# Four-layer block of linear attention, mixture of experts, softmax attention, feed-forward

A Trainium2 kernel in raw Bass, and a series of changes to it. Each change is traced through the code, then its result is given.

The kernel keeps `X` and the work areas in SBUF and takes every sequence through the layers `LA`, `MOE`, `SA` and `FFN`. Each engine has its own instruction stream, and `over_sequences` writes its steps: a few sequences with integer `i`, a `Fori` body of two steps with `i` in a register, and the last two sequences as integers again. In the `SA` layer `pe` writes scores into `SB_`, `dve` takes maxima, `act` takes exponentials into `pr`, `pool` normalises them, and `pe` transposes them through `PB` and multiplies by `V`. Meanwhile `pe`, `dve` and `pool` build the queries and keys of sequence `i + 1`. Counting semaphores such as `c_max`, `c_exp`, `c_rec`, `c_pn` and `c_t` order every hand-over, with wait values computed from the sequence and the quad number `n`.

## The inputs

The reference program's inputs, by name, type and shape:

~~~text
L0_attn_x: float32 [16, 256, 128]
L0_attn_W_qkv: float32 [384, 128]
L0_attn_W_out: float32 [128, 128]
L0_ffn_centroids: float32 [16, 128]
L0_ffn_expert_biases: float32 [16]
L0_ffn_Wr: float32 [16, 128, 128]
L0_ffn_br: float32 [16, 128]
L0_ffn_Ws: float32 [2, 128, 128]
L0_ffn_bs: float32 [2, 128]
L1_attn_ln_gamma: float32 [128]
L1_attn_ln_beta: float32 [128]
L1_attn_w_qkv: float32 [128, 3072]
L1_attn_w_out: float32 [1024, 128]
L1_ffn_w1_w: float32 [512, 128]
L1_ffn_w1_s: float32 [512]
L1_ffn_w2_w: float32 [512, 128]
L1_ffn_w2_s: float32 [512]
L1_ffn_h1_w: float32 [512, 512]
L1_ffn_h1_s: float32 [512]
L1_ffn_h2_w: float32 [512, 512]
L1_ffn_h2_s: float32 [512]
L1_ffn_w3_w: float32 [128, 512]
L1_ffn_w3_s: float32 [128]
~~~

## The kernel

This version passes the check below. Parts that the changes do not touch are left out, as marked.

~~~python
import concourse.bass as bass
from concourse import mybir
from contextlib import ExitStack
def block_kernel(nc, x, w, const, out):
    F32 = mybir.dt.float32
    F32R = mybir.dt.float32r
    U32 = mybir.dt.uint32
    ALU = mybir.AluOpType
    ACT = mybir.ActivationFunctionType
    AX = mybir.AxisListType
    P = 128
    SEQS, LEN, E = x.shape
    T = LEN // P
    EPS = 1e-5
    LA_GROUPS, LA_PER_GROUP, LA_D = 4, 4, 8
    LA_HEADS = LA_GROUPS * LA_PER_GROUP
    EXPERTS, PER_BANK = 16, 4
    UNITS_B = T * EXPERTS // PER_BANK
    HEADS, D = 16, 64
    PAIRS = HEADS // 2
    INNER = HEADS * D
    BLK = 512
    BLOCKS = 3 * INNER // BLK
    HALF = D // 2
    QUAD = P // HALF
    QUADS = HEADS // QUAD
    HID_T = 512 // P
    LAYERS = 4
    CHUNKS = 4
    CHUNK = SEQS * T // CHUNKS
    LA, MOE, SA, FFN = range(LAYERS)
    ctx = ExitStack()
    with ctx:
        def sb(name, shape, dt=F32):
            return ctx.enter_context(nc.sbuf_tensor(name, shape, dt))
        def sem(name):
            return ctx.enter_context(nc.semaphore(name))
        X = sb("X", [P, SEQS * T, E])
# ... lines 39 to 84 left out
            def carve(*shape):
                n = 1
                for s in shape:
                    n *= s
                a = work[:, top[0]:top[0] + n]
                top[0] += n
                assert top[0] <= size
                names = "abcde"[:len(shape)]
                if len(shape) > 1:
                    a = a.rearrange(f"p ({' '.join(names)}) -> p {' '.join(names)}",
                                    **{c: s for c, s in zip(names, shape)})
                return a
            return carve
        MOE_WORK, LA_WORK = 2900, 11900
        U = first_set.enter_context(nc.sbuf_tensor("U", [P, SEQS * T, E], F32))
        WrT = first_set.enter_context(nc.sbuf_tensor("WrT", [P, EXPERTS * E], F32))
        moe_work = first_set.enter_context(nc.sbuf_tensor("moe_work", [P, MOE_WORK], F32))
        la_work = first_set.enter_context(nc.sbuf_tensor("la_work", [P, LA_WORK], F32))
        w_qkv = first_set.enter_context(nc.sbuf_tensor("w_qkv", [P, 3 * INNER], F32))
        first_set.close()
        SECOND = (2 * (2 * PAIRS * LEN + T * INNER) + 3 * QUAD * T * LEN + 2 * PAIRS * LEN + 4 * BLK
                  + 3 * HEADS * T)
        MOE_END = SEQS * T * E + EXPERTS * E + MOE_WORK
        assert SECOND >= MOE_END + LA_WORK + 3 * INNER
        work2 = second_set.enter_context(nc.sbuf_tensor("work2", [P, SECOND], F32))
        w_hi = second_set.enter_context(nc.sbuf_tensor("w_hi", [P, 3 * INNER], F32R))
        w_lo = second_set.enter_context(nc.sbuf_tensor("w_lo", [P, 3 * INNER], F32R))
        sx_hi = second_set.enter_context(nc.sbuf_tensor("sx_hi", [P, 2, LEN], F32R))
        sx_lo = second_set.enter_context(nc.sbuf_tensor("sx_lo", [P, 2, LEN], F32R))
        second_set.close()
        THIRD = 2 * 2 * 2 * LEN + 3 * HID_T * LEN + 2 * T * E
        work3 = third_set.enter_context(nc.sbuf_tensor("work3", [P, THIRD], F32))
        def pair(name, *shape):
            return [third_set.enter_context(nc.sbuf_tensor(f"{name}_{part}", [P, *shape], F32R))
                    for part in ("hi", "lo")]
        h2S = pair("h2", HID_T, HID_T * P)
        hS, f1S = pair("fh", HID_T, LEN), pair("ff", HID_T, LEN)
        third_set.enter_context(nc.sbuf_tensor("gap", [P, SECOND - THIRD - 2 * (HID_T * HID_T * P + 2 * HID_T * LEN)],
# ... lines 123 to 131 left out
        bank = [ctx.enter_context(nc.psum_tensor(f"bank{b}", [P, BLK], F32)) for b in range(8)]
        Y = bank[0]
        Yt = Y[:, 0:T * E].rearrange("p (t e) -> p t e", t=T)
        NT = Y[:, 256:256 + LEN]
# ... lines 136 to 153 left out
        def reached(count):
            return max(count, 0) if isinstance(count, int) else count
        def at_most_all(count):
            return min(count, SEQS) if isinstance(count, int) else count
        def wait_apart(eng, s, value, held, held_value):
            if not isinstance(value, int):
                eng.lower_val(value)
            eng.wait_ge(held, held_value)
            eng.wait_ge(s, value)
        def i_is(i, *ns):
            return isinstance(i, int) and i in ns
        class Chain:
            def __init__(self, eng, s, per_step):
                self.eng, self.s, self.n = eng, s, per_step
            def begin(self, i):
                self.i, self.k = i, 0
            def mark(self, ins):
                ins.then_inc(self.s, 1)
                self.k += 1
            def need(self, back=0):
                self.eng.wait_ge(self.s, reached(self.i * self.n + self.k - back))
            def need_apart(self):
                wait_apart(self.eng, self.s, self.i * self.n + self.k, s_x[0], 16)
            def end(self):
                assert self.k == self.n, (self.k, self.n)
        def over_sequences(eng, step, peeled=2):
            for i in range(peeled):
                step(i, i % 2)
            with eng.Fori(peeled // 2, SEQS // 2 - 1) as j:
                for p in range(2):
                    step(eng.snap(j * 2 + p), p)
            step(SEQS - 2, 0)
            step(SEQS - 1, 1)
        def seq_tiles(buf, i):
            return buf[:, bass.ds(i * T, T), :] if not isinstance(i, int) else buf[:, i * T:(i + 1) * T, :]
        def tile_of(buf, i, t):
            return (buf[:, bass.ds(i * T + t, 1), :] if not isinstance(i, int)
                    else buf[:, i * T + t:i * T + t + 1, :])
        def seq_cols(buf, i):
            return buf[:, bass.ds(i * LEN, LEN)] if not isinstance(i, int) else buf[:, i * LEN:(i + 1) * LEN]
        POST = [0, 1, 1, 1, 1]
        PRE = [1, 1, 2, 1, 0]
        ROUNDS = [a + b for a, b in zip(POST, PRE)]
        def norm_vector(dve, r, ch, y_of, y_count=1, fine=False):
            def stats(src):
                for t in range(T):
                    ch.mark(nc.vector.bn_stats(stat[:, t, :], src(t)))
# ... lines 201 to 205 left out
            def post_stats(i, p):
                dve.wait_ge(y_ready[r - 1], (i + 1) * y_count)
                stats(lambda t: y_of(p)[:, t, :])
# ... lines 209 to 225 left out
                def both(i, p):
                    piece(i, p)
                    aggregate(i, p)
# ... lines 229 to 250 left out
        def norm_marks(r):
            return T * ROUNDS[r] + (T if PRE[r] == 2 else 0)
        def rstd_pool(pool, r, i, k):
            wait_apart(pool, n_stats[r], i * ROUNDS[r] + k + 1, s_nhalf, 1)
            nc.gpsimd.tensor_scalar(ve[:, :], mv[:, :, 1], EPS, None, ALU.add).then_inc(p_chain[r], 1)
            pool.wait_ge(p_chain[r], i * ROUNDS[r] + k + 1)
            nc.gpsimd.tensor_tensor(rstd[:, :], ve[:, :], nhalf[:, 0:T], ALU.pow).then_inc(n_rstd[r], 1)
        def residual_pool(pool, r, i):
            pool.wait_ge(n_yn[r], i + 1)
            xs = seq_tiles(X, i)
            nc.gpsimd.tensor_tensor(xs, xs, yn[:, :, :], ALU.add).then_inc(n_x[r], 1)
        def norm_pool(pool, r, i, k):
            rstd_pool(pool, r, i, k)
            if k == 0 and POST[r]:
                residual_pool(pool, r, i)
            if k == ROUNDS[r] - 1 and r == 1:
                pool.wait_ge(n_xn[r], i + 1)
                nc.gpsimd.tensor_copy(seq_tiles(U, i), xn[:, :, :]).then_inc(n_u[r], 1)
        def norm_tensor(pe, r, i, NT=NT):
            pe.wait_ge(n_xn[r], i + 1)
# ... lines 271 to 274 left out
        def norm_scalar(act, r, i, NT=NT):
            act.wait_ge(n_tp[r], i + 1)
            if r == 2:
                ins = nc.scalar.activation(seq_cols(XnT, i), NT, ACT.Identity, bias=gb[:, 1:2], scale=gb[:, 0:1])
            else:
                ins = nc.scalar.activation(seq_cols(XnT, i), NT, ACT.Copy)
            ins.then_inc(n_xnT[r], 1)
        def pool_xT(pool, l, i, p):
            last_use, per_seq = ((a_v, 1), (b_x, UNITS_B))[l]
            pool.wait_ge(last_use, reached(per_seq * (i - 1)))
            if l == MOE and i_is(i, 0, 1):
                pool.wait_ge(a_v, SEQS)
                pool.wait_ge(n_xnT[1], i + 1)
            nc.gpsimd.tensor_copy(xT[:, p, :], seq_cols(XnT, i)).then_inc(x_ready[l], 1)
        carve = carver(la_work, LA_WORK)
        VA = LA_D + 1
# ... lines 291 to 303 left out
        QKB, TB, NB = bank[1], bank[2], bank[3]
        KTB = TB[:, 256:256 + P]
        STB = TB[:, 256:256 + LA_HEADS * VA]
        SC = bank[4:8]
        N = NB[:, 0:T * LA_HEADS * VA]
        NH = N.rearrange("p (h c) -> p h c", c=VA)
# ... lines 310 to 316 left out
        UNITS_A = 2 * LA_GROUPS
# ... lines 318 to 368 left out
        def la_mask_vector(dve, i, g, t):
# ... lines 370 to 373 left out
            nc.vector.tensor_tensor(at[:, u % 4, :, :], SC[u % 4][:, :].rearrange("p (j l) -> p j l", j=LA_PER_GROUP),
                                    tri4, ALU.mult).then_inc(a_m, 1)
        def la_ktok_tensor(pe, i, p):
            pe.wait_ge(a_va, i + 1)
# ... lines 378 to 380 left out
        def la_ktok_scalar(act, i):
            act.wait_ge(a_kt, i + 1)
            act.wait_ge(a_sg, reached(i))
            nc.scalar.activation(ktok, KTB, ACT.Copy).then_inc(a_ktok, 1)
        def la_state_tensor(pe, i, p):
            pe.wait_ge(a_ktok, i + 1)
            nc.tensor.matmul(STB, ktok, va[:, p, 0, :], start=True, stop=True).then_inc(a_sg, 1)
# ... lines 388 to 427 left out
        def la_turn_scalar(act, i):
            act.wait_ge(a_ot, i + 1)
            act.wait_ge(y_ready[LA], reached(i))
            nc.scalar.activation(oT, TB[:, 0:LEN], ACT.Copy).then_inc(a_oT, 1)
        def la_out_tensor(pe, i):
            pe.wait_ge(a_oT, i + 1)
# ... lines 434 to 442 left out
        ZB = bank[4:8]
# ... lines 444 to 464 left out
        def first_rstd_pool(pool, c):
            pool.wait_ge(z_stats, c + 1)
            nc.gpsimd.tensor_scalar(zve[:, c % 2, :], zmv[:, c % 2, :, 1], EPS, None, ALU.add).then_inc(z_ve, 1)
            pool.wait_ge(z_ve, c + 1)
            if c >= 2:
# ... lines 470 to 486 left out
        LA_LAG = 2
# ... lines 488 to 503 left out
        RB, SHB = bank[1], bank[0]
        XB0, XB = bank[2:4], bank[4:8]
        def unit_bank(p, b, t):
            return XB[(p * (UNITS_B - T) + (b - 1) * T + t) % 4] if b else XB0[t]
# ... lines 508 to 512 left out
        ACCS = 1 + EXPERTS - PER_BANK + 1
        def added(i, e, t):
            return (i * ACCS + 1 + e - PER_BANK) * T + t + 1
# ... lines 516 to 528 left out
        MOE_ROUTER_MARKS, MOE_ROUTER_PARTS = 13, 8
        MOE_EXP_PART = 4
        def moe_router_vector(dve, ch, i, p, part):
# ... lines 532 to 541 left out
            elif part == 2:
                ch.need_apart()
                nc.vector.tensor_scalar(nm, t8[:, :, 0], -1.0, None, ALU.mult).then_inc(b_nm, 1)
                for t in range(T):
                    ch.mark(nc.vector.max_index(ix8[:, t, :], t8[:, t, :], zr[:, t, :]))
# ... lines 547 to 567 left out
        def moe_router_scalar(act, i, p):
            act.wait_ge(b_nm, i + 1)
            act.wait_ge(b_g, reached(i))
            for t in range(T):
                nc.scalar.activation(ez[:, t, :], zr[:, t, :], ACT.Exp, bias=nm[:, t:t + 1],
                                     accum_out=zs[:, t:t + 1])
            for t in range(T):
                ins = nc.scalar.activation(e2[:, t, :], t8[:, t, 0:2], ACT.Exp, bias=nm[:, t:t + 1])
            ins.then_inc(b_e, 1)
        def moe_gates_scalar(act, i, p):
            act.wait_ge(b_gt, i + 1)
            act.wait_ge(b_sh, reached(i - 1))
            nc.scalar.activation(gT[:, p, :], RB[0:EXPERTS, 256:256 + LEN], ACT.Copy).then_inc(b_gs, 1)
        def moe_shared_tensor(pe, i, p):
            pe.wait_ge(b_gs, i + 1)
# ... lines 583 to 607 left out
        def moe_expert_vector(dve, i, p, e):
            b, k = e // PER_BANK, e % PER_BANK
            for t in range(T):
# ... lines 611 to 613 left out
                nc.vector.scalar_tensor_tensor(
                    acc[:, p, t, :], unit_bank(p, b, t)[:, k * E:(k + 1) * E], gates[:, p, t, e:e + 1],
                    acc[:, p, t, :], ALU.mult, ALU.add).then_inc(b_acc, 1)
        def moe_block_scalar(act, i, p):
            for t in range(T):
                act.wait_ge(b_x, i * UNITS_B + t + 1)
                if t == 0:
                    act.wait_ge(b_tsum, reached(i))
                for e in range(PER_BANK):
                    ins = nc.scalar.activation(tmp[:, t, e, :], XB0[t][:, e * E:(e + 1) * E], ACT.Copy,
                                               scale=gates[:, p, t, e:e + 1])
                ins.then_inc(b_tmp, 1)
        def moe_block_pool(pool, i):
# ... lines 627 to 630 left out
            pool.wait_ge(b_acc, reached(i * T * ACCS))
            nc.gpsimd.tensor_tensor(tsum, tmp[:, :, 0, :], tmp[:, :, 1, :], ALU.add).then_inc(b_tsum, 1)
        def moe_end_vector(dve, i, p):
            dve.wait_ge(b_tsum, i + 1)
            dve.wait_ge(b_acc, (i + 1) * T * ACCS - T)
            nc.vector.tensor_tensor(acc[:, p, :, :], acc[:, p, :, :], tsum, ALU.add).then_inc(b_acc, T)
        MOE_SLOTS = ((("norm", 0), ("router", 0)), (("norm", 1), ("router", 1)), (("router", 2),),
# ... lines 638 to 644 left out
        oTs = carve(2, PAIRS, LEN)
        assert MOE_END <= 3 * QUAD * T * LEN + 2 * PAIRS * LEN
        nmax = carve(HEADS, T)
        psum_ = carve(HEADS, T)
        prec = carve(HEADS, T)
        V = carve(2, T, INNER)
        QT = carve(2, QUADS, 2 * LEN)
        KT = carve(2, QUADS, 2 * LEN)
        rc = carve(2, BLK)
        rs_ = carve(2, BLK)
        SB_, PB, VB, OB = bank[1:5], bank[5:7], bank[7], bank[0]
        UB_ = {"q": SB_[0], "k": SB_[1], "v": VB}
        c_s, c_max, c_exp, c_rec, c_pn, c_t, c_pta, c_ptv, c_v, c_oe, c_y = (
            sem(n) for n in ("c_s", "c_max", "c_exp", "c_rec", "c_pn", "c_t", "c_pta", "c_ptv", "c_v", "c_oe", "c_y"))
        c_whi, c_w, c_xhi, c_x = (sem(n) for n in ("c_whi", "c_w", "c_xhi", "c_x"))
        c_junit = sem("c_junit")
        c_jv = sem("c_jv")
        c_js = sem("c_js")
        c_rope = sem("c_rope")
        UNITS_S, ROPES, VS = 3 * QUADS, 2 * QUADS, QUADS
        KINDS = "vqk"
        def units_done(i, a, kind):
            return i * UNITS_S + 3 * a + KINDS.index(kind) + 1
        def ropes_done(i, a, kind):
            return i * ROPES + 2 * a + "qk".index(kind) + 1
        def sa_weights_pool(pool, part):
            for b in range(BLOCKS):
                c = slice(b * BLK, (b + 1) * BLK)
                if part == 0:
                    nc.gpsimd.tensor_copy(w_hi[:, c], w_qkv[:, c]).then_inc(c_whi, 1)
                else:
                    pool.wait_ge(c_whi, b + 1)
                    nc.gpsimd.tensor_tensor(w_lo[:, c], w_qkv[:, c], w_hi[:, c], ALU.subtract).then_inc(c_w, 1)
        def sa_input_pool(pool, i, p):
            pool.wait_ge(n_xnT[2], i + 1)
            pool.wait_ge(c_junit, reached(UNITS_S * (i - 1)))
            nc.gpsimd.tensor_copy(sx_hi[:, p, :], seq_cols(XnT, i)).then_inc(c_xhi, 1)
            wait_apart(pool, c_xhi, i + 1, s_nhalf, 1)
            nc.gpsimd.tensor_tensor(sx_lo[:, p, :], seq_cols(XnT, i), sx_hi[:, p, :], ALU.subtract).then_inc(c_x, 1)
        FIRST_BANKS = bank[1:8]
        FIRST_UNITS = [(a, kind) for a in range(QUADS) for kind in KINDS]
        def first_bank(a, kind):
            return FIRST_BANKS[(3 * a + KINDS.index(kind)) % len(FIRST_BANKS)]
        def sa_first_wait(pe, a, kind):
            k = 3 * a + KINDS.index(kind) - len(FIRST_BANKS)
            if k >= 0:
                a_, kind_ = k // 3, KINDS[k % 3]
# ... lines 692 to 695 left out
        def sa_unit_tensor(pe, i, p, a, kind, bank_):
            if a == 0 and kind == KINDS[0]:
                pe.wait_ge(c_x, i + 1)
            if kind == "v":
                t, b = a // 2, a % 2
                tokens, columns = slice(t * P, (t + 1) * P), slice(2 * INNER + b * BLK, 2 * INNER + (b + 1) * BLK)
                ins = split_product(bank_[:, :], (sx_hi[:, p, tokens], sx_lo[:, p, tokens]),
                                    (w_hi[:, columns], w_lo[:, columns]), True, True)
            else:
                for s in range(2):
                    c0 = "qk".index(kind) * INNER + (2 * a + s) * P
                    ins = split_product(bank_[:, s * LEN:(s + 1) * LEN], (w_hi[:, c0:c0 + P], w_lo[:, c0:c0 + P]),
                                        (sx_hi[:, p, :], sx_lo[:, p, :]), True, True)
            ins.then_inc(c_junit, 1)
        def sa_rope_vector(dve, i, a, kind, bank_, part):
            ru = 2 * a + "qk".index(kind)
            src = bank_[:, :].rearrange("p (s l) -> p s l", s=2)
            if part == 0:
                dve.wait_ge(c_junit, units_done(i, a, kind))
                dve.wait_ge(c_rope, reached(i * ROPES + ru - 1))
                table = rope_cos[:, :].rearrange("p (o l) -> p o l", o=1).to_broadcast([P, 2, LEN])
                dst = rc[:, ru % 2, :].rearrange("p (s l) -> p s l", s=2)
            else:
                src, table = src[:, ::-1, :], rope_sin[:, :, :]
                dst = rs_[:, ru % 2, :].rearrange("p (s l) -> p s l", s=2)
            if kind == "q":
                ins = nc.vector.scalar_tensor_tensor(dst, src, D ** -0.5, table, ALU.mult, ALU.mult)
            else:
                ins = nc.vector.tensor_tensor(dst, src, table, ALU.mult)
            if part == 1:
                ins.then_inc(c_jv, 1)
        def sa_rope_pool(pool, i, p, a, kind):
            ru = 2 * a + "qk".index(kind)
            pool.wait_ge(c_jv, ropes_done(i, a, kind))
            nc.gpsimd.tensor_tensor((QT if kind == "q" else KT)[:, p, a, :], rc[:, ru % 2, :], rs_[:, ru % 2, :],
                                    ALU.add).then_inc(c_rope, 1)
        def sa_v_scalar(act, i, p, a, bank_):
            act.wait_ge(c_junit, units_done(i, a, "v"))
            t, b = a // 2, a % 2
            nc.scalar.activation(V[:, p, t, b * BLK:(b + 1) * BLK], bank_[:, :], ACT.Copy).then_inc(c_js, 1)
        def sa_scores_tensor(pe, i, p, a):
            n = i * QUADS + a
            pe.wait_ge(c_rope, ropes_done(i, a, "k"))
            pe.wait_ge(c_exp, QUAD * n)
            for t in range(T):
                for s in range(2):
                    for j in range(QUAD):
# ... lines 743 to 746 left out
                        if t == T - 1 and s == 1:
                            ins.then_inc(c_s, 1)
        def sa_max_vector(dve, i, a, j):
            n = i * QUADS + a
            dve.wait_ge(c_s, QUAD * n + j + 1)
            nc.vector.tensor_reduce(nmax[:, QUAD * a + j, :], SB_[j][:, :].rearrange("p (t k) -> p t k", t=T),
                                    AX.X, ALU.max, negate=True).then_inc(c_max, 1)
        def sa_exp_scalar(act, i, a, j):
            n, h = i * QUADS + a, QUAD * a + j
            act.wait_ge(c_max, QUAD * n + j + 1)
            act.wait_ge(c_t, reached(QUAD * (n - 2) + j + 1))
            for t in range(T):
                ins = nc.scalar.activation(pr[:, a % 2, j, t, :], SB_[j][:, t * LEN:(t + 1) * LEN], ACT.Exp,
                                           bias=nmax[:, h, t:t + 1], accum_out=psum_[:, h, t:t + 1])
            ins.then_inc(c_exp, 1)
        def sa_rec_vector(dve, i, a, k):
            n, h = i * QUADS + a, QUAD * a + 2 * k
            dve.wait_ge(c_exp, QUAD * n + 2 * k + 2)
            nc.vector.reciprocal(prec[:, h:h + 2, :], psum_[:, h:h + 2, :]).then_inc(c_rec, 1)
        def sa_norm_pool(pool, i, a, j):
            n, h = i * QUADS + a, QUAD * a + j
            wait_apart(pool, c_rec, 2 * n + j // 2 + 1, s_nhalf, 1)
            for t in range(T):
                ins = nc.gpsimd.tensor_scalar(pr[:, a % 2, j, t, :], pr[:, a % 2, j, t, :], prec[:, h, t:t + 1], None,
                                              ALU.mult)
            ins.then_inc(c_pn, 1)
        def sa_turn_tensor(pe, i, a, j):
            n = i * QUADS + a
            pe.wait_ge(c_pn, QUAD * n + j + 1)
            if j < 2:
                pe.wait_ge(c_ptv, reached(2 * (n - 1) + j + 1))
            else:
                pe.wait_ge(c_pta, 2 * n + j - 1)
            for kt in range(T):
                for t in range(T):
                    ins = nc.tensor.transpose(PB[j % 2][:, kt * LEN + t * P:kt * LEN + (t + 1) * P],
                                              pr[:, a % 2, j, t, kt * P:(kt + 1) * P], ident[:, :])
            ins.then_inc(c_t, 1)
        def sa_turn_scalar(act, i, a, j):
            n = i * QUADS + a
            act.wait_ge(c_t, QUAD * n + j + 1)
            act.wait_ge(c_v, reached(2 * (n - 1) + 1))
            nc.scalar.activation(pT[:, j, :, :], PB[j % 2][:, :].rearrange("p (t q) -> p t q", t=T), ACT.Copy)\
                .then_inc(c_pta, 1)
        def sa_turn_vector(dve, i, a, j):
            n = i * QUADS + a
            dve.wait_ge(c_t, QUAD * n + j + 1)
            dve.wait_ge(c_v, reached(2 * (n - 1) + 2))
            nc.vector.tensor_copy(pT[:, j, :, :], PB[j % 2][:, :].rearrange("p (t q) -> p t q", t=T))\
                .then_inc(c_ptv, 1)
        def sa_pv_tensor(pe, i, p, a, k):
            n = i * QUADS + a
            pe.wait_ge(c_pta if k == 0 else c_ptv, 2 * n + 2)
            if k == 0:
                pe.wait_ge(c_oe, reached(n))
                if a == 0:
                    pe.wait_ge(c_js, VS * (i + 1))
            for kt in range(T):
                for e in range(2):
                    h = QUAD * a + 2 * k + e
                    ins = nc.tensor.matmul(OB[e * D:(e + 1) * D, k * LEN:(k + 1) * LEN], V[:, p, kt, h * D:(h + 1) * D],
                                           pT[:, 2 * k + e, kt, :], start=(kt == 0), stop=(kt == T - 1))
            ins.then_inc(c_v, 1)
        def sa_pv_scalar(act, i, p, a):
            act.wait_ge(c_v, 2 * (i * QUADS + a) + 2)
            nc.scalar.activation(oTs[:, p, 2 * a:2 * a + 2, :], OB[:, :].rearrange("p (q l) -> p q l", q=2), ACT.Copy)\
                .then_inc(c_oe, 1)
        def sa_out_tensor(pe, i, p, t, bank_):
            pe.wait_ge(c_oe, (i + 1) * QUADS)
            for q in range(PAIRS):
                ins = nc.tensor.matmul(bank_[:, 0:E], oTs[:, p, q, t * P:(t + 1) * P], w_out[:, q, :],
                                       start=(q == 0), stop=(q == PAIRS - 1))
            ins.then_inc(c_y, 1)
        def sa_out_scalar(act, i, t, bank_):
            act.wait_ge(c_y, T * i + t + 1)
            if t == 0:
                act.wait_ge(n_yn[3], reached(i))
            nc.scalar.activation(ysb[:, t, :], bank_[:, 0:E], ACT.Copy).then_inc(y_ready[SA], 1)
        SA_FIRST_PIECES = [(a, kind) for a in range(QUADS) for kind in "qk"][:ROUNDS[2] * 2]
        SA_FIRST_ROUNDS = SA_FIRST_PIECES[::2]
        SA_INPUT_SLOT = 1
        SA_PIECES = {3: (0, 1), 0: (1, 2), 1: (2, 2), 2: (3, 2)}
        SA_Y_SLOTS, SA_NT_SLOT = (1, 2), 3
        YB = SB_[2]
        def before(i, p, a):
            if a > 0:
                return i, p, a - 1
            return None if i_is(i, 0) else (i - 1, 1 - p, QUADS - 1)
        def behind(i, back):
            return None if isinstance(i, int) and i < back else i - back
# ... lines 837 to 843 left out
        GB, UB = (bank[1], bank[3]), (bank[2], bank[4])
        HB = bank[5:7]
# ... lines 846 to 852 left out
        def ffn_weights_scalar(act, pieces):
            for k in pieces:
                nc.scalar.activation(ffn_weights[k][1], ffn_weights[k][0], ACT.Copy).then_inc(d_whi, 1)
        def ffn_weights_vector(dve, pieces):
            for k in pieces:
                full, hi, lo = ffn_weights[k]
                dve.wait_ge(d_whi, k + 1)
                nc.vector.tensor_tensor(lo, full, hi, ALU.subtract).then_inc(d_w, 1)
        CHECK = wF.shape[1] // SEQS
        cube = work2[:, MOE_END:MOE_END + 2 * CHECK].rearrange("p (a c) -> p a c", a=2)
        d_square, d_cube, d_excess, d_checked, d_row, d_count, d_ternary = (
            sem(n) for n in ("d_square", "d_cube", "d_excess", "d_checked", "d_row", "d_count", "d_ternary"))
        def ffn_excess_pool(pool, i, p):
            if i_is(i, 0):
                pool.wait_ge(s_w[FFN], 16 * 7)
                pool.wait_ge(y_ready[LA], SEQS)
            part = wF[:, bass.ds(i * CHECK, CHECK)] if not isinstance(i, int) else wF[:, i * CHECK:(i + 1) * CHECK]
            wait_apart(pool, d_checked, reached(i - 1), s_nhalf, 1)
            nc.gpsimd.tensor_tensor(cube[:, p, :], part, part, ALU.mult).then_inc(d_square, 1)
            wait_apart(pool, d_square, i + 1, s_nhalf, 1)
            nc.gpsimd.tensor_tensor(cube[:, p, :], cube[:, p, :], part, ALU.mult).then_inc(d_cube, 1)
            wait_apart(pool, d_cube, i + 1, s_nhalf, 1)
            nc.gpsimd.tensor_tensor(cube[:, p, :], cube[:, p, :], part, ALU.subtract).then_inc(d_excess, 1)
        def ffn_excess_scalar(act, i, p):
            row = excess[:, bass.ds(i, 1)] if not isinstance(i, int) else excess[:, i:i + 1]
            act.wait_ge(d_excess, i + 1)
            nc.scalar.activation(cube[:, p, :], cube[:, p, :], ACT.Abs, accum_out=row).then_inc(d_checked, 1)
        def ffn_row_vector(dve):
            dve.wait_ge(d_checked, SEQS)
            nc.vector.tensor_reduce(ternary_row[:, :], excess[:, :], AX.X, ALU.add).then_inc(d_row, 1)
        def ffn_count_tensor(pe):
# ... lines 884 to 891 left out
        EARLY = 2 + HID_T
        EARLY_SLOTS = {0: (0, 1), 1: (2, 3), 2: (4, 5)}
        def ffn_input_vector(dve, i):
# ... lines 895 to 898 left out
            nc.vector.tensor_tensor(xS[1][:, :], seq_cols(XnT, i), xS[0][:, :], ALU.subtract).then_inc(d_x, 1)
        def ffn_split_vector(dve, i, m, full, parts, hi_done, done):
            b = slice(2 * m, 2 * m + 2)
            nc.vector.tensor_copy(parts[0][:, b, :], full[:, b, :]).then_inc(hi_done, 1)
            dve.wait_ge(hi_done, 2 * i + m + 1)
            nc.vector.tensor_tensor(parts[1][:, b, :], full[:, b, :], parts[0][:, b, :], ALU.subtract)\
# ... lines 905 to 924 left out
        def ffn_in_vector(dve, i):
            for m in range(2):
                dve.wait_ge(d_tanh, 2 * i + m + 1)
                dve.wait_ge(d_h, reached(2 * (i - 1) + m + 1))
                nc.vector.scalar_tensor_tensor(gg[:, m, :, :].rearrange("p k l -> p (k l)"),
                                               tg[:, m, :, :].rearrange("p k l -> p (k l)"), 1.0, GB[m][:, :],
                                               ALU.add, ALU.mult).then_inc(d_gg, 1)
                dve.wait_ge(d_gg, 2 * i + m + 1)
                dve.wait_ge(d_u, 2 * i + m + 1)
# ... lines 934 to 1003 left out
        def _(pool):
            nc.gpsimd.memset(nhalf[:, :], -0.5).then_inc(s_nhalf, 1)
            pool.wait_ge(s_nhalf, 1)
            for c in range(CHUNKS):
                first_rstd_pool(pool, c)
# ... lines 1009 to 1030 left out
            def moe_step(i, p):
                lag = not i_is(i, 0)
                if lag:
                    rstd_pool(pool, 2, i - 1, 0)
                    residual_pool(pool, 2, i - 1)
                    rstd_pool(pool, 2, i - 1, 1)
                moe_block_pool(pool, i)
                ffn_excess_pool(pool, i, p)
                if not i_is(i, SEQS - 2, SEQS - 1):
                    pool_xT(pool, MOE, i + 2, p)
                if lag:
                    rstd_pool(pool, 2, i - 1, 2)
# ... lines 1043 to 1051 left out
            def sa_step(i, p):
                more = not (i_is(i, SEQS - 1))
                for a in range(QUADS):
# ... lines 1055 to 1058 left out
                        residual_pool(pool, 3, two)
                    if a == 2 and two is not None:
                        rstd_pool(pool, 3, two, 1)
                    if a == SA_INPUT_SLOT and not i_is(i, SEQS - 2, SEQS - 1):
                        sa_input_pool(pool, i + 2, p)
                    for j in range(2):
                        sa_norm_pool(pool, i, a, j)
                    if more:
                        sa_rope_pool(pool, i + 1, 1 - p, a, "q")
                    for j in range(2, 4):
                        sa_norm_pool(pool, i, a, j)
                    if more:
                        sa_rope_pool(pool, i + 1, 1 - p, a, "k")
            over_sequences(pool, sa_step, 4)
            for i in (SEQS - 2, SEQS - 1):
                for k in range(ROUNDS[3]):
                    norm_pool(pool, 3, i, k)
            def ffn_step(i, p):
                if not (i_is(i, 0)):
                    norm_pool(pool, 4, i - 1, 0)
            over_sequences(pool, ffn_step)
            norm_pool(pool, 4, SEQS - 1, 0)
        @block.vector
        def _(dve):
            chains = [Chain(dve, v_chain[r], n) for r, n in enumerate(
                (norm_marks(0), norm_marks(1), norm_marks(2), norm_marks(3), norm_marks(4)))]
            def run_piece(r, pieces, k, i, p):
                ch = chains[r]
                if k == 0:
                    ch.begin(i)
                ch.i = i
                pieces[k](i, p)
                if k == len(pieces) - 1:
                    ch.end()
# ... lines 1093 to 1126 left out
            dve.wait_ge(s_wsh, 1)
            nc.vector.tensor_scalar(Wsh[:, :], Wsh[:, :], 0.5, None, ALU.mult).then_inc(s_wsh, 1)
            la_step(SEQS, 0)
            for part in range(MOE_EXP_PART, MOE_ROUTER_PARTS):
# ... lines 1131 to 1135 left out
            def moe_step(i, p):
                moe_start_vector(dve, i, p)
                for slot, works in enumerate(MOE_SLOTS):
                    moe_expert_vector(dve, i, p, PER_BANK + slot)
                    for what, part in works:
                        if what == "norm" and not i_is(i, 0):
                            run_piece(2, n2, part, i - 1, 1 - p)
                        if what == "router" and not i_is(i, SEQS - 1):
                            if part == 0:
                                rch.begin(i + 1)
                            moe_router_vector(dve, rch, i + 1, 1 - p, part)
                moe_end_vector(dve, i, p)
            over_sequences(dve, moe_step)
            for a, kind in FIRST_UNITS:
                if kind == "v":
                    continue
                for part in range(2):
                    sa_rope_vector(dve, 0, a, kind, first_bank(a, kind), part)
                if (a, kind) in SA_FIRST_PIECES:
                    k = SA_FIRST_PIECES.index((a, kind))
                    for piece in ((k // 2 * 3, k // 2 * 3 + 1) if k % 2 == 0 else (k // 2 * 3 + 2,)):
                        run_piece(2, n2, piece, SEQS - 1, 1)
            ffn_row_vector(dve)
            n3 = norm_vector(dve, 3, chains[3], lambda p: ysb, T)
            def sa_step(i, p):
                for a in range(QUADS):
                    last = before(i, p, a)
                    more = not i_is(i, SEQS - 1)
                    for j in range(2):
                        sa_max_vector(dve, i, a, j)
                    if last:
                        for j in range(2, 4):
                            sa_turn_vector(dve, last[0], last[2], j)
                    for j in range(2, 4):
                        sa_max_vector(dve, i, a, j)
                    sa_rec_vector(dve, i, a, 0)
                    if more:
                        for part in range(2):
                            sa_rope_vector(dve, i + 1, a, "q", UB_["q"], part)
                        sa_rope_vector(dve, i + 1, a, "k", UB_["k"], 0)
                    sa_rec_vector(dve, i, a, 1)
                    if more:
                        sa_rope_vector(dve, i + 1, a, "k", UB_["k"], 1)
                    elif a in EARLY_SLOTS:
                        ffn_weights_vector(dve, EARLY_SLOTS[a])
                    k, back = SA_PIECES[a]
                    of = behind(i, back)
                    if of is not None:
                        run_piece(3, n3, k, of, p if back == 2 else 1 - p)
            over_sequences(dve, sa_step, 4)
            for j in range(2, 4):
                sa_turn_vector(dve, SEQS - 1, QUADS - 1, j)
            for k in range(1, len(n3)):
                run_piece(3, n3, k, SEQS - 2, 0)
            nc.vector.tensor_scalar(s1h[:, :], fs[:, 0, :], 0.5, None, ALU.mult).then_inc(s_fs, 1)
            dve.wait_ge(s_fs, 1)
            nc.vector.tensor_tensor(s12[:, :], s1h[:, :], fs[:, 1, :], ALU.mult).then_inc(s_fs, 1)
            dve.wait_ge(s_fs, 2)
            ffn_input_vector(dve, 0)
# ... lines 1195 to 1223 left out
        def _(act):
# ... lines 1225 to 1231 left out
            def la_step(i, p):
# ... lines 1233 to 1242 left out
                if more:
                    la_ktok_scalar(act, i + 1)
            over_sequences(act, la_step, 4)
            moe_router_scalar(act, 0, 0)
            la_step(SEQS, 0)
            moe_gates_scalar(act, 0, 0)
            norm_scalar(act, 1, SEQS - 1, TB[:, 0:LEN])
            act.wait_ge(s_w[SA], 16 * 4)
            def moe_step(i, p):
                if not i_is(i, 0):
                    ffn_excess_scalar(act, i - 1, 1 - p)
                if not i_is(i, SEQS):
                    moe_block_scalar(act, i, p)
                if not i_is(i, SEQS - 1, SEQS):
                    moe_router_scalar(act, i + 1, 1 - p)
                if not i_is(i, 0, 1):
                    norm_scalar(act, 2, i - 2)
                if not i_is(i, SEQS - 1, SEQS):
                    moe_gates_scalar(act, i + 1, 1 - p)
            over_sequences(act, moe_step, 4)
            moe_step(SEQS, 0)
            for a in range(QUADS):
                sa_v_scalar(act, 0, 0, a, first_bank(a, "v"))
            norm_scalar(act, 2, SEQS - 1)
            def sa_step(i, p):
                for a in range(QUADS):
                    last = before(i, p, a)
                    for j in range(QUAD):
                        sa_exp_scalar(act, i, a, j)
                    if a in SA_Y_SLOTS and not i_is(i, 0):
                        sa_out_scalar(act, i - 1, SA_Y_SLOTS.index(a), YB)
                    if a == SA_NT_SLOT and behind(i, 2) is not None:
                        norm_scalar(act, 3, i - 2, YB[:, 0:LEN])
                    for j in range(2):
                        sa_turn_scalar(act, i, a, j)
                    if last:
                        sa_pv_scalar(act, *last)
                    if not i_is(i, SEQS - 1):
                        sa_v_scalar(act, i + 1, 1 - p, a, UB_["v"])
                    elif a in EARLY_SLOTS:
                        if a == 0:
                            act.wait_ge(s_w[FFN], 16 * 7)
                            act.wait_ge(c_junit, SEQS * UNITS_S)
                        ffn_weights_scalar(act, EARLY_SLOTS[a])
            over_sequences(act, sa_step, 4)
            sa_pv_scalar(act, SEQS - 1, 1, QUADS - 1)
            for t in range(T):
                sa_out_scalar(act, SEQS - 1, t, SB_[2 + t])
            norm_scalar(act, 3, SEQS - 2, SB_[0][:, 0:LEN])
            act.wait_ge(s_fs, 2)
            ffn_in_scalar(act, 0)
            ffn_weights_scalar(act, range(EARLY, EARLY + HID_T))
            def gelu(i, product, dst, written, done):
                for m in range(2):
# ... lines 1297 to 1313 left out
        def _(pe):
# ... lines 1315 to 1360 left out
            def moe_block_tensor(i, p, b):
                for t in range(T):
                    moe_unit_tensor(pe, i, p, b * T + t)
            for b in range(3):
                moe_block_tensor(0, 0, b)
            def moe_step(i, p):
                more = not i_is(i, SEQS - 1)
                if more:
                    moe_router_tensor(pe, i + 1, 1 - p)
                moe_block_tensor(i, p, 3)
                if not i_is(i, 0, 1):
                    pe.wait_ge(b_acc, i * T * ACCS + T)
                    norm_tensor(pe, 2, i - 2)
                if more:
                    for b in range(2):
                        moe_block_tensor(i + 1, 1 - p, b)
                    moe_gates_tensor(pe, i + 1, 1 - p)
                    moe_shared_tensor(pe, i + 1, 1 - p)
                    moe_block_tensor(i + 1, 1 - p, 2)
# ... lines 1380 to 1390 left out
            def sa_step(i, p):
                for a in range(QUADS):
                    n = i * QUADS + a
                    last = before(i, p, a)
                    more = not i_is(i, SEQS - 1)
                    pe.wait_ge(c_jv, ROPES * (i + 1) + 2 * a if more else ROPES * SEQS)
                    sa_scores_tensor(pe, i, p, a)
                    if last:
                        for j in range(2, 4):
                            sa_turn_tensor(pe, last[0], last[2], j)
                    if more:
                        pe.wait_ge(c_js, VS * (i + 1) + a)
                        sa_unit_tensor(pe, i + 1, 1 - p, a, "v", UB_["v"])
                    if last:
                        for k in range(2):
                            sa_pv_tensor(pe, *last, k)
                    if more:
                        pe.wait_ge(c_exp, QUAD * n + 1)
                        sa_unit_tensor(pe, i + 1, 1 - p, a, "q", UB_["q"])
                        pe.wait_ge(c_exp, QUAD * n + 2)
                        sa_unit_tensor(pe, i + 1, 1 - p, a, "k", UB_["k"])
                    if a in SA_Y_SLOTS and not i_is(i, 0):
                        pe.wait_ge(c_exp, QUAD * n + 3)
                        sa_out_tensor(pe, i - 1, 1 - p, SA_Y_SLOTS.index(a), YB)
                    if a == SA_NT_SLOT and behind(i, 2) is not None:
                        pe.wait_ge(c_exp, QUAD * n + 3)
                        norm_tensor(pe, 3, i - 2, YB)
                    for j in range(2):
                        sa_turn_tensor(pe, i, a, j)
                    if a in SA_Y_SLOTS and not i_is(i, 0):
                        pe.wait_ge(y_ready[SA], T * (i - 1) + SA_Y_SLOTS.index(a) + 1)
                    if a == SA_NT_SLOT and behind(i, 2) is not None:
                        pe.wait_ge(n_xnT[3], i - 1)
            over_sequences(pe, sa_step, 4)
            for j in range(2, 4):
                sa_turn_tensor(pe, SEQS - 1, QUADS - 1, j)
            for k in range(2):
                sa_pv_tensor(pe, SEQS - 1, 1, QUADS - 1, k)
            pe.wait_ge(c_exp, QUAD * QUADS * SEQS)
            for t in range(T):
                sa_out_tensor(pe, SEQS - 1, 1, t, SB_[2 + t])
            norm_tensor(pe, 3, SEQS - 2, SB_[0])
            ffn_count_tensor(pe)
            pe.wait_ge(d_w, EARLY)
            pe.wait_ge(n_xnT[3], SEQS - 1)
            pe.wait_ge(y_ready[SA], T * SEQS)
            pe.wait_ge(c_pta, 2 * QUADS * SEQS)
            pe.wait_ge(c_ptv, 2 * QUADS * SEQS)
            pe.wait_ge(c_oe, QUADS * SEQS)
            ffn_in_tensor(pe, 0)
            def ffn_steps(short):
# ... lines 1442 to 1462 left out
_WEIGHTS = {
# ... lines 1464 to 1487 left out
def _constants(np):
# ... lines 1489 to 1502 left out
    cos, sin = (np.tile(f_(ang).astype(f).T, (4, 1)) for f_ in (np.cos, np.sin))
# ... lines 1504 to 1506 left out
def kernel(**inputs):
# ... lines 1508 to 1513 left out
    def given(name, a):
        a = np.ascontiguousarray(a)
        arrays[f"in_{name}"] = a
        return nc.dram_tensor(f"in_{name}", a.shape, mb.dt.from_np(a.dtype), kind="ExternalInput").ap()
# ... lines 1518 to 1523 left out
    out = nc.dram_tensor("out_0", shape, mb.dt.float32, kind="ExternalOutput").ap()
# ... lines 1525 to 1528 left out
~~~

## The check

Each version is built for the chip and then run in the instruction-level simulator with its race detector on. The run must end, and the outputs must be finite and agree with the reference within bounds. A version can fail by a data race (a PSUM bank conflict among them), a semaphore race, a deadlock, NaN or inf, wrong values, a read of memory that it has not written, or a refusal by the build. The simulator fills memory that was never written with NaN and refuses most reads of bytes that still belong to an earlier tile.

## Change 1, to the kernel above

~~~diff
--- before.py
+++ after.py
@@ -867,11 +867,11 @@
                 pool.wait_ge(s_w[FFN], 16 * 7)
                 pool.wait_ge(y_ready[LA], SEQS)
             part = wF[:, bass.ds(i * CHECK, CHECK)] if not isinstance(i, int) else wF[:, i * CHECK:(i + 1) * CHECK]
-            wait_apart(pool, d_checked, reached(i - 1), s_nhalf, 1)
+            pool.wait_ge(d_checked, reached(i - 1))
             nc.gpsimd.tensor_tensor(cube[:, p, :], part, part, ALU.mult).then_inc(d_square, 1)
-            wait_apart(pool, d_square, i + 1, s_nhalf, 1)
+            pool.wait_ge(d_square, i + 1)
             nc.gpsimd.tensor_tensor(cube[:, p, :], cube[:, p, :], part, ALU.mult).then_inc(d_cube, 1)
-            wait_apart(pool, d_cube, i + 1, s_nhalf, 1)
+            pool.wait_ge(d_cube, i + 1)
             nc.gpsimd.tensor_tensor(cube[:, p, :], cube[:, p, :], part, ALU.subtract).then_inc(d_excess, 1)
         def ffn_excess_scalar(act, i, p):
             row = excess[:, bass.ds(i, 1)] if not isinstance(i, int) else excess[:, i:i + 1]
~~~

The three `wait_apart` calls in `ffn_excess_pool`, on `d_checked`, `d_square` and `d_cube`, become plain `pool.wait_ge` calls with the same values. Two things are to be checked: whether each register-valued wait ahead of a `tensor_tensor` that takes `part` at a register offset can be built, and whether these waits alone order every access to `cube[:, p, :]`.

`residual_pool` puts `pool.wait_ge(n_yn[r], i + 1)` straight ahead of a `tensor_tensor` on `xs`, which is `bass.ds(i * T, T)` of `X`. The new waits have that form: a value `i - 1` or `i + 1`, then a `tensor_tensor` on `bass.ds(i * CHECK, CHECK)`. `wait_apart` itself ends in `eng.wait_ge(s, value)`. Only the early `eng.lower_val(value)` and the wait for `s_nhalf` are gone, and `pool` passed `pool.wait_ge(s_nhalf, 1)` at its start. The waits build and lose no ordering.

`cube` has two halves, chosen by parity. `ffn_excess_scalar` adds one to `d_checked` per sequence, so `i - 1` means that sequences 0 to i-2 are finished, and i-2 last used this half. For sequences 0 and 1 the value is 0. `d_square` and `d_cube` at `i + 1` hold each later operation until the one before is complete; the Trainium skill's GPSIMD Engine Reference makes such a completion wait the ordering between Pool instructions. `act` waits for `d_excess` at `i + 1`. It serves i-2 at the head of its step i-1, so `pool`'s wait for its half ends.

Verdict: it passes the check.

Result: the version passed the check.

## Change 2, to the kernel above

~~~diff
--- before.py
+++ after.py
@@ -679,7 +679,7 @@
             pool.wait_ge(n_xnT[2], i + 1)
             pool.wait_ge(c_junit, reached(UNITS_S * (i - 1)))
             nc.gpsimd.tensor_copy(sx_hi[:, p, :], seq_cols(XnT, i)).then_inc(c_xhi, 1)
-            wait_apart(pool, c_xhi, i + 1, s_nhalf, 1)
+            pool.wait_ge(c_xhi, i + 1)
             nc.gpsimd.tensor_tensor(sx_lo[:, p, :], seq_cols(XnT, i), sx_hi[:, p, :], ALU.subtract).then_inc(c_x, 1)
         FIRST_BANKS = bank[1:8]
         FIRST_UNITS = [(a, kind) for a in range(QUADS) for kind in KINDS]
@@ -1069,7 +1069,7 @@
                         sa_norm_pool(pool, i, a, j)
                     if more:
                         sa_rope_pool(pool, i + 1, 1 - p, a, "k")
-            over_sequences(pool, sa_step, 4)
+            over_sequences(pool, sa_step)
             for i in (SEQS - 2, SEQS - 1):
                 for k in range(ROUNDS[3]):
                     norm_pool(pool, 3, i, k)
@@ -1421,7 +1421,7 @@
                         pe.wait_ge(y_ready[SA], T * (i - 1) + SA_Y_SLOTS.index(a) + 1)
                     if a == SA_NT_SLOT and behind(i, 2) is not None:
                         pe.wait_ge(n_xnT[3], i - 1)
-            over_sequences(pe, sa_step, 4)
+            over_sequences(pe, sa_step)
             for j in range(2, 4):
                 sa_turn_tensor(pe, SEQS - 1, QUADS - 1, j)
             for k in range(2):
~~~

`sa_input_pool` now waits on `c_xhi` with a plain `pool.wait_ge`, and the `sa_step` loops of `pool` and `pe` peel two sequences instead of four. Two things are to be checked: whether the register-valued wait on `c_xhi` builds and holds the read of `sx_hi` until its copy is complete, and whether every wait value and slice in both loops is right from sequence 2.

`sa_input_pool` opens with `pool.wait_ge(n_xnT[2], i + 1)`, a register-valued wait on this engine, and reads `seq_cols(XnT, i)` at a register offset. The wait on `c_xhi` has the same value and precedes an operand of the same form, so it builds. Each call's copy adds one to `c_xhi`, and the `tensor_tensor` that reads `sx_hi[:, p, :]` still stands behind `i + 1`. The dropped wait, for `s_nhalf` at 1, was passed at the start of the `pool` stream.

`over_sequences` with two peeled starts `j` at 1, so the registers hold 2 to SEQS-3 and `p` is their parity. `i_is` is false for a register, `behind(i, 2)` gives None only to integers below 2, and `before` only to 0, so sequence 2 takes the full branches. `reached` leaves registers unclamped, but `n` starts at 8: `c_ptv` is waited for at 15, `c_exp` at 32, `n_xnT[3]` at 1. `pool` fetches sequence 4 with `c_junit` at 12 * 3 = 36, all units of sequences 0 to 2. No value is negative, and the halves of `sx_hi`, `QT` and `V` follow `p`.

Verdict: it passes the check.

Result: the version passed the check.

## Change 3, on top of change 2

~~~diff
--- before.py
+++ after.py
@@ -679,7 +679,7 @@
             pool.wait_ge(n_xnT[2], i + 1)
             pool.wait_ge(c_junit, reached(UNITS_S * (i - 1)))
             nc.gpsimd.tensor_copy(sx_hi[:, p, :], seq_cols(XnT, i)).then_inc(c_xhi, 1)
-            pool.wait_ge(c_xhi, i + 1)
+            wait_apart(pool, c_xhi, i + 1, s_nhalf, 1)
             nc.gpsimd.tensor_tensor(sx_lo[:, p, :], seq_cols(XnT, i), sx_hi[:, p, :], ALU.subtract).then_inc(c_x, 1)
         FIRST_BANKS = bank[1:8]
         FIRST_UNITS = [(a, kind) for a in range(QUADS) for kind in KINDS]
@@ -1182,7 +1182,7 @@
                     of = behind(i, back)
                     if of is not None:
                         run_piece(3, n3, k, of, p if back == 2 else 1 - p)
-            over_sequences(dve, sa_step, 4)
+            over_sequences(dve, sa_step)
             for j in range(2, 4):
                 sa_turn_vector(dve, SEQS - 1, QUADS - 1, j)
             for k in range(1, len(n3)):
@@ -1284,7 +1284,7 @@
                             act.wait_ge(s_w[FFN], 16 * 7)
                             act.wait_ge(c_junit, SEQS * UNITS_S)
                         ffn_weights_scalar(act, EARLY_SLOTS[a])
-            over_sequences(act, sa_step, 4)
+            over_sequences(act, sa_step)
             sa_pv_scalar(act, SEQS - 1, 1, QUADS - 1)
             for t in range(T):
                 sa_out_scalar(act, SEQS - 1, t, SB_[2 + t])
~~~

`sa_input_pool` returns to `wait_apart` on `c_xhi`, and the `sa_step` loops of `dve` and `act` now also peel two sequences instead of four. Two things are to be checked: whether the mark count of `chains[3]` is the same on entering and leaving the `dve` loop body, and whether every `act` wait and slice built from `i - 1` or `i - 2` is right from sequence 2.

`SA_PIECES` gives `a` of 0, 1 and 2 the pieces 1, 2 and 3 of sequence i-2, and `a` of 3 piece 0 of sequence i-1. Step 0 runs none. In step 1 `behind(1, 2)` is None, but `behind(1, 1)` is 0, so piece 0 of sequence 0 runs after `ch.begin`. The loop is entered with exactly piece 0's marks in `k`. Each step in the body runs pieces 1 to 3 and then begins the next sequence, where `begin` sets `k` to 0 and piece 0 marks again. Entry and exit agree, and `ch.i = i` carries the register, so the values hold on every trip.

`act` at sequence 2 calls `sa_out_scalar(act, i - 1, ...)`: `c_y` at T + 1 for the first tile and `n_yn[3]` at 1. `norm_scalar(act, 3, i - 2, ...)` waits for `n_tp[3]` at 1 and writes `XnT` from column 0. With `n` from 8, `c_t` is awaited at 25 or more. `oTs` and `V` take their halves from `p`. In `pool`, `wait_apart` ends in the same wait on `c_xhi`, with `s_nhalf` long since 1.

Verdict: it passes the check.

Result: the version passed the check.

## Change 4, to the kernel above

~~~diff
--- before.py
+++ after.py
@@ -654,8 +654,8 @@
         rs_ = carve(2, BLK)
         SB_, PB, VB, OB = bank[1:5], bank[5:7], bank[7], bank[0]
         UB_ = {"q": SB_[0], "k": SB_[1], "v": VB}
-        c_s, c_max, c_exp, c_rec, c_pn, c_t, c_pta, c_ptv, c_v, c_oe, c_y = (
-            sem(n) for n in ("c_s", "c_max", "c_exp", "c_rec", "c_pn", "c_t", "c_pta", "c_ptv", "c_v", "c_oe", "c_y"))
+        c_s, c_max, c_exp, c_rec, c_pn, c_pna, c_t, c_pta, c_ptv, c_v, c_oe, c_y = (
+            sem(n) for n in ("c_s", "c_max", "c_exp", "c_rec", "c_pn", "c_pna", "c_t", "c_pta", "c_ptv", "c_v", "c_oe", "c_y"))
         c_whi, c_w, c_xhi, c_x = (sem(n) for n in ("c_whi", "c_w", "c_xhi", "c_x"))
         c_junit = sem("c_junit")
         c_jv = sem("c_jv")
@@ -766,13 +766,18 @@
         def sa_norm_pool(pool, i, a, j):
             n, h = i * QUADS + a, QUAD * a + j
             wait_apart(pool, c_rec, 2 * n + j // 2 + 1, s_nhalf, 1)
-            for t in range(T):
-                ins = nc.gpsimd.tensor_scalar(pr[:, a % 2, j, t, :], pr[:, a % 2, j, t, :], prec[:, h, t:t + 1], None,
-                                              ALU.mult)
-            ins.then_inc(c_pn, 1)
+            parts = prec[:, h, :].rearrange("p (t o) -> p t o", o=1).to_broadcast([P, T, LEN])
+            nc.gpsimd.tensor_tensor(pr[:, a % 2, j, :, :], pr[:, a % 2, j, :, :], parts, ALU.mult).then_inc(c_pn, 1)
+        def sa_norm_scalar(act, i, a, j):
+            n, h = i * QUADS + a, QUAD * a + j
+            act.wait_ge(c_rec, 2 * n + j // 2 + 1)
+            for t in range(T):
+                ins = nc.scalar.activation(pr[:, a % 2, j, t, :], pr[:, a % 2, j, t, :], ACT.Copy,
+                                           scale=prec[:, h, t:t + 1])
+            ins.then_inc(c_pna, 1)
         def sa_turn_tensor(pe, i, a, j):
             n = i * QUADS + a
-            pe.wait_ge(c_pn, QUAD * n + j + 1)
+            pe.wait_ge(c_pn if j < 2 else c_pna, 2 * n + j % 2 + 1)
             if j < 2:
                 pe.wait_ge(c_ptv, reached(2 * (n - 1) + j + 1))
             else:
@@ -1065,8 +1070,6 @@
                         sa_norm_pool(pool, i, a, j)
                     if more:
                         sa_rope_pool(pool, i + 1, 1 - p, a, "q")
-                    for j in range(2, 4):
-                        sa_norm_pool(pool, i, a, j)
                     if more:
                         sa_rope_pool(pool, i + 1, 1 - p, a, "k")
             over_sequences(pool, sa_step, 4)
@@ -1166,16 +1169,13 @@
                     if last:
                         for j in range(2, 4):
                             sa_turn_vector(dve, last[0], last[2], j)
-                    for j in range(2, 4):
-                        sa_max_vector(dve, i, a, j)
-                    sa_rec_vector(dve, i, a, 0)
                     if more:
-                        for part in range(2):
-                            sa_rope_vector(dve, i + 1, a, "q", UB_["q"], part)
-                        sa_rope_vector(dve, i + 1, a, "k", UB_["k"], 0)
+                        sa_rope_vector(dve, i + 1, a, "q", UB_["q"], 0)
                     sa_rec_vector(dve, i, a, 1)
                     if more:
-                        sa_rope_vector(dve, i + 1, a, "k", UB_["k"], 1)
+                        sa_rope_vector(dve, i + 1, a, "q", UB_["q"], 1)
+                        for part in range(2):
+                            sa_rope_vector(dve, i + 1, a, "k", UB_["k"], part)
                     elif a in EARLY_SLOTS:
                         ffn_weights_vector(dve, EARLY_SLOTS[a])
                     k, back = SA_PIECES[a]
@@ -1273,6 +1273,8 @@
                         sa_out_scalar(act, i - 1, SA_Y_SLOTS.index(a), YB)
                     if a == SA_NT_SLOT and behind(i, 2) is not None:
                         norm_scalar(act, 3, i - 2, YB[:, 0:LEN])
+                    for j in range(2, 4):
+                        sa_norm_scalar(act, i, a, j)
                     for j in range(2):
                         sa_turn_scalar(act, i, a, j)
                     if last:
@@ -1401,14 +1403,14 @@
                     if more:
                         pe.wait_ge(c_js, VS * (i + 1) + a)
                         sa_unit_tensor(pe, i + 1, 1 - p, a, "v", UB_["v"])
-                    if last:
-                        for k in range(2):
-                            sa_pv_tensor(pe, *last, k)
                     if more:
                         pe.wait_ge(c_exp, QUAD * n + 1)
                         sa_unit_tensor(pe, i + 1, 1 - p, a, "q", UB_["q"])
                         pe.wait_ge(c_exp, QUAD * n + 2)
                         sa_unit_tensor(pe, i + 1, 1 - p, a, "k", UB_["k"])
+                    if last:
+                        for k in range(2):
+                            sa_pv_tensor(pe, *last, k)
                     if a in SA_Y_SLOTS and not i_is(i, 0):
                         pe.wait_ge(c_exp, QUAD * n + 3)
                         sa_out_tensor(pe, i - 1, 1 - p, SA_Y_SLOTS.index(a), YB)
~~~

Normalisation of `pr` for `j` of 2 and 3 moves to `sa_norm_scalar` with `c_pna`, and the max, reciprocal, rope and `sa_pv_tensor` calls of the steps are edited. Two things are to be checked: whether `c_max` and `c_rec` reach every value their waiters need, and whether `sa_norm_scalar` sits in `act` order without a circular wait through `c_pna`.

A `dve` step keeps `for j in range(2):` around `sa_max_vector`, and the loop over 2 and 3 is deleted, so `c_max` gains 2 per quad. `sa_exp_scalar` waits for `c_max` at `QUAD * n + j + 1`. At quad 0 `act` finishes heads 0 and 1, leaving `c_exp` at 2, and stops at head 2, which needs `c_max` at 3.

`dve` goes on through rope part 0 of "q", whose unit `pe` issues once `c_exp` is 1. Then `sa_rec_vector(dve, i, a, 1)` waits for `c_exp` at 2 + 2 = 4. The next `sa_max_vector` belongs to `a` of 1, behind this reciprocal, and the Trainium skill's PSUM page gives VectorE a strict FIFO queue. `act` waits for `dve` and `dve` for `act`.

A second fault is the deleted `sa_rec_vector(dve, i, a, 0)`: `c_rec` gains 1 per quad where `sa_norm_scalar` needs 2 at quad 0. `sa_norm_scalar` would meet it later, since `act` stops at head 2, ahead of that call. `sa_norm_scalar` stands after its quad's four exponentials, and `c_pna` is first needed in `pe`'s next quad, so its position adds no circle.

Verdict: it deadlocks.

Result: the version deadlocked.

~~~text
DeadlockException: Deadlock detected!
simulate(): machine quiescent with 8 timeline(s) still parked — deadlock:
  Core 0: DVE waits for ACT, ACT waits for DVE.
  The program has branches, so an instruction said to be still to come may never run.
  Core 0: DVE is stuck at I-3175 (Reciprocal, kernel.py:765): c_exp (Sem213) is 2 and must be >= 4. ACT I-5118 (Activation, kernel.py:759) would add 1, but comes 2 instructions after I-5116, where ACT is stuck; 125 more instructions would add to it.
  Core 0: ACT is stuck at I-5116 (EventSemaphore, just before kernel.py:759): c_max (Sem212) is 2 and must be >= 3. DVE I-3182 (TensorReduce, kernel.py:752) would add 1, but comes 5 instructions after I-3175, where DVE is stuck; 61 more instructions would add to it.
[cut]
~~~

## Change 5, on top of change 1

~~~diff
--- before.py
+++ after.py
@@ -765,7 +765,7 @@
             nc.vector.reciprocal(prec[:, h:h + 2, :], psum_[:, h:h + 2, :]).then_inc(c_rec, 1)
         def sa_norm_pool(pool, i, a, j):
             n, h = i * QUADS + a, QUAD * a + j
-            wait_apart(pool, c_rec, 2 * n + j // 2 + 1, s_nhalf, 1)
+            pool.wait_ge(c_rec, 2 * n + j // 2 + 1)
             for t in range(T):
                 ins = nc.gpsimd.tensor_scalar(pr[:, a % 2, j, t, :], pr[:, a % 2, j, t, :], prec[:, h, t:t + 1], None,
                                               ALU.mult)
@@ -1069,7 +1069,7 @@
                         sa_norm_pool(pool, i, a, j)
                     if more:
                         sa_rope_pool(pool, i + 1, 1 - p, a, "k")
-            over_sequences(pool, sa_step, 4)
+            over_sequences(pool, sa_step)
             for i in (SEQS - 2, SEQS - 1):
                 for k in range(ROUNDS[3]):
                     norm_pool(pool, 3, i, k)
~~~

`sa_norm_pool` now waits on `c_rec` with a plain `pool.wait_ge`, and the `pool` loop over `sa_step` peels two sequences instead of four. Two things are to be checked: whether every `pool` wait value and slice is right when `i` is a register from sequence 2, and whether the register-valued wait on `c_rec` builds and holds each read of `prec` until it is written.

With two peeled, `pool` runs sequences 2 to SEQS-3 from a register and the last two as integers, where `i_is(i, SEQS - 2, SEQS - 1)` and `more` must act. At sequence 2, `sa_rope_pool` for sequence 3 waits for `c_jv` at 8 * 3 + 1 = 25 and writes the half `1 - p`. `sa_input_pool` for sequence 4 waits for `n_xnT[2]` at 5 and `c_junit` at 36 and reads `bass.ds(i * LEN, LEN)`. `residual_pool` takes `X` through `seq_tiles`, which has a register form. `pr` and `prec` are indexed by `a`, `j`, `t` and `h`, all Python integers. Each is right.

The value on `c_rec`, `2 * n + j // 2 + 1`, is a register times a constant plus a constant, the form of `ropes_done` in `pool.wait_ge(c_jv, ...)`, so it builds. `sa_rec_vector` adds one per pair of heads, two per quad: at `n` of 8, 16 are past and number 17 writes heads 0 and 1. Heads `j` of 0 and 1 wait for 17, heads 2 and 3 for 18. The omitted `s_nhalf` was already 1. Every read of `prec` follows its reciprocal's completion.

Verdict: it passes the check.

Result: the version passed the check.
